# A change to a kernel

A Trainium2 kernel in raw Bass. Each change is traced through the code before it is run; then its result is given, and at the end why.

## The inputs

The reference program's inputs, by name, type and shape:

~~~text
x: float32 [64, 128, 256]
adj: int32 [64, 128, 128]
L0_gnn_attn_w: float32 [3, 512]
L0_gnn_attn_b: float32 [3]
L0_gnn_W1: float32 [3, 256, 1024]
L0_gnn_b1: float32 [3, 1024]
L0_gnn_W2: float32 [3, 1024, 256]
L0_gnn_b2: float32 [3, 256]
L0_gnn_g1: float32 [3, 256]
L0_gnn_beta1: float32 [3, 256]
L0_gnn_g2: float32 [3, 256]
L0_gnn_beta2: float32 [3, 256]
L1_gnn_W: float32 [256, 256]
L1_gnn_a: float32 [512, 1]
L2_gnn_weights: float32 [2, 256, 256]
L2_gnn_bias: float32 [16, 256]
L3_gnn_W: float32 [256, 256]
L3_gnn_b: float32 [256]
L3_gnn_attn: float32 [256, 256]
~~~

## The kernel

This version passes the check below. Parts that the changes do not touch are left out, as marked.

~~~python
import concourse.bass as bass
from concourse import mybir
from contextlib import ExitStack
F32, F16, BF16, I32 = mybir.dt.float32, mybir.dt.float16, mybir.dt.bfloat16, mybir.dt.int32
ALU, ACT, AX = mybir.AluOpType, mybir.ActivationFunctionType, mybir.AxisListType
B, N, D = 64, 128, 256
G = 4
NG = B // G
T = G * N
L = 3
KD = D // 128
H = 4 * D
KH = H // 128
STEPS = L * NG
EPS = 1e-5
SLOPE = 0.2
FAR = 9e15
# ... lines 18 to 23 stand in the diff
    with ctx:
        def sb(name, shape, dt=F32):
            return ctx.enter_context(nc.sbuf_tensor(name, shape, dt))
        def sem(name):
            return ctx.enter_context(nc.semaphore(name))
        mask = sb("mask", [128, NG, G, N], BF16)
        w1h = sb("w1h", [128, L, KD, H], F16)
        w1l = sb("w1l", [128, L, KD, H], F16)
        w2h = sb("w2h", [128, L, KH, D], F16)
        w2l = sb("w2l", [128, L, KH, D], F16)
        aw = sb("aw", [128, L, 2 * D])
        ab = sb("ab", [128, L])
        g1b = sb("g1b", [128, L, D])
        betab = sb("betab", [128, L, D])
        g2b = sb("g2b", [128, L, D])
        beta2b = sb("beta2b", [128, L, D])
        b1c = sb("b1c", [128, L, KH])
        g1c = sb("g1c", [128, L, KD])
        beta1c = sb("beta1c", [128, L, KD])
        gt = sb("gt", [128, 2, KH, T], F16)
        stage = gt[:, :, :, :].rearrange("p a k t -> p (a k t)").bitcast(F32)
        ht = sb("ht", [128, 2, KD, T], F16)
        g32 = sb("g32", [128, HB, T])
        z = sb("z", [128, G, D])
        z2 = sb("z2", [128, G, D])
        hb = sb("hb", [128, 2, G, D])
# ... lines 50 to 58 stand in the diff
        rinv = sb("rinv", [128, G])
        st1 = sb("st1", [128, G, 6])
        mv1 = sb("mv1", [128, G, 2])
        ve1 = sb("ve1", [128, G])
        rstd1 = sb("rstd1", [128, G])
        st2 = sb("st2", [128, G, 6])
        mv2 = sb("mv2", [128, G, 2])
        ve2 = sb("ve2", [128, G])
        rstd2 = sb("rstd2", [128, G])
        hid = bank[0:HB]
        ff = bank[3:5]
        agg = bank[5:7]
# ... lines 71 to 81 stand in the diff
        g1c_ready = sem("g1c_ready")
        w_split = sem("w_split")
        const_ready = sem("const_ready")
        init_chain = sem("init_chain")
        x_ready = sem("x_ready")
        cols_done = sem("cols_done")
# ... lines 88 to 107 left out
        gl_done = sem("gl_done")
        ff_ready = sem("ff_ready")
        ln2_chain = sem("ln2_chain")
        var2_ready = sem("var2_ready")
        rstd2_ready = sem("rstd2_ready")
        z2_ready = sem("z2_ready")
# ... lines 114 to 148 stand in the diff
        @block.gpsimd
        def _(eng):
            eng.memset(ident[:, :], 0.0).then_inc(init_chain, 1)
            eng.memset(half[:, :], -0.5).then_inc(const_ready, 1)
# ... lines 153 to 165 stand in the diff
            def root(var_ready, rstd_ready, ve, rstd, s):
                eng.wait_ge(var_ready, s + 1)
                eng.tensor_tensor(out=rstd[:, :], in0=ve[:, :], in1=half[:, :], op=ALU.pow).then_inc(rstd_ready, 1)
            def gain1(s, l):
                eng.wait_ge(z_ready, s + 1)
                eng.tensor_tensor(out=hb[:, s & 1, :, :], in0=z[:, :, :], in1=wide(g1b, l), op=ALU.mult)\
                   .then_inc(hb_chain, 1)
                eng.wait_ge(hb_chain, s + 2)
                eng.tensor_tensor(out=hb[:, s & 1, :, :], in0=hb[:, s & 1, :, :], in1=wide(betab, l), op=ALU.add)\
                   .then_inc(hb_ready, 1)
            def gain2(s, slot, l):
                eng.wait_ge(z2_ready, s + 1)
                eng.tensor_tensor(out=xs[:, slot, :, :], in0=z2[:, :, :], in1=wide(g2b, l), op=ALU.mult)\
                   .then_inc(x_chain, 1)
# ... lines 180 to 213 stand in the diff
                    ins = eng.activation(v[:, g, :], v[:, g, :], ACT.Exp, bias=nm[:, g:g + 1],
                                         accum_out=rs[:, g:g + 1])
                ins.then_inc(exp_done, 1)
            def heads(s):
                for k in range(KD):
                    eng.wait_ge(ht_ready, KD * s + k + 1)
                    eng.activation(ht[:, 0, k, :], agg[k][:, :], ACT.Copy).then_inc(hth_done, 1)
            def pt_copy(s):
                eng.wait_ge(pt_ready, s + 1)
                eng.activation(pts[:, :, :].rearrange("p g n -> p (g n)"), sp[:, :], ACT.Copy).then_inc(pt_copied, 1)
            def gelus(t, l, first=False, more=1):
                if not first:
                    eng.wait_ge(ff_ready, G * t)
                for m in range(KH):
                    eng.wait_ge(hid_ready, KH * t + m + 1)
                    if not (first and m < HB):
                        eng.wait_ge(gl_done, KH * t + reuse(m))
                    eng.activation(g32[:, m % HB, :], hid[m % HB][:, :], ACT.Gelu, scale=1.0 / WS,
                                   bias=b1c[:, l, m:m + 1]).then_inc(gelu_done, 1)
                    eng.wait_ge(gelu_done, KH * t + m + 1)
                    eng.activation(gt[:, 0, m, :], g32[:, m % HB, :], ACT.Copy).then_inc(gh_done, 1)
                    if m == PT_AT and more:
                        pt_copy(t + 1)
            exps(0)
            pt_copy(0)
            heads(0)
            exps(1)
            eng.wait_ge(b1_ready, L)
# ... lines 242 to 248 stand in the diff
            gelus(STEPS - 2, L - 1)
            heads(STEPS - 1)
            gelus(STEPS - 1, L - 1, more=0)
        @block.tensor
        def _(eng):
            def spread(s):
                eng.wait_ge(cols_done, 2 * G * (s + 1))
                for g in range(G):
                    ins = eng.transpose(sp[:, g * N:(g + 1) * N], sij[:, G + g:G + g + 1].to_broadcast([128, 128]),
                                        ident[:, :])
                ins.then_inc(spread_ready, 1)
            def turn(s):
                eng.wait_ge(exp_done, s + 1)
                for g in range(G):
                    ins = eng.transpose(sp[:, g * N:(g + 1) * N], v[:, g, :], ident[:, :])
                ins.then_inc(pt_ready, 1)
            def gather(s, slot, first=False):
                eng.wait_ge(pt_copied, s + 1)
                eng.wait_ge(x_ready, s + 1)
                if not first:
                    eng.wait_ge(htl_done, KD * s)
                for g in range(G):
# ... lines 271 to 280 stand in the diff
                eng.wait_ge(z_ready, s + 1)
                for k in range(KD):
                    for g in range(G):
                        ins = eng.transpose(agg[k][:, g * N:(g + 1) * N], z[:, g, k * 128:(k + 1) * 128], ident[:, :])
                    ins.then_inc(ht_ready, 1)
            def up(t, l, first, more):
                for m in range(KH):
                    if m == 0:
                        eng.wait_ge(htl_done, KD * (t + 1))
                    if not (first and m < HB):
                        eng.wait_ge(gelu_done, KH * t + reuse(m))
                    n = 0
                    for k in range(KD):
                        for w, a in ((w1h, 0), (w1h, 1), (w1l, 0)):
                            ins = eng.matmul(hid[m % HB][:, :], w[:, l, k, m * 128:(m + 1) * 128], ht[:, a, k, :],
# ... lines 296 to 300 left out
                    if m == AGG_AT and more >= 1:
                        gather(t + 1, (t + 1) & (NG - 1))
            def down(t, l, g, first=False):
                if g == 0:
                    eng.wait_ge(b1_ready, L) if first else eng.wait_ge(z2_ready, t)
                for k in range(KH):
                    eng.wait_ge(gh_done, KH * t + k + 1) if g == 0 else None
                    eng.wait_ge(gl_done, KH * t + k + 1) if g == 0 else None
                    for a, w in ((0, w2h), (0, w2l), (1, w2h)):
                        ins = eng.matmul(pair(ff, g), gt[:, a, k, g * N:(g + 1) * N], w[:, l, k, :],
# ... lines 311 to 322 stand in the diff
                up(t, l, first, more)
                for g in range(G):
                    down(t, l, g, first)
                    if g == 1 and more >= 2:
# ... lines 327 to 334 stand in the diff
            step(STEPS - 2, L - 1, more=1)
# ... lines 336 to 373 stand in the diff
                    for a in range(2):
                        if not first or g:
                            eng.wait_ge(cols_done, 2 * G * s + 2 * g + a - 1)
                        ins = eng.scalar_tensor_tensor(out=junk[:, a, :], in0=xs[:, slot, g, :], scalar=1.0,
                                                       in1=aw[:, l, a * D:(a + 1) * D], op0=ALU.mult, op1=ALU.mult,
                                                       accum_out=sij[:, a * G + g:a * G + g + 1])
                        ins.then_inc(cols_done, 1)
            def scores(s, l):
                eng.wait_ge(cols_done, 2 * G * (s + 1))
                eng.wait_ge(spread_ready, s + 1)
                eng.scalar_tensor_tensor(out=v[:, :, :], in0=sp[:, :].rearrange("p (g n) -> p g n", g=G),
                                         scalar=ab[:, l:l + 1] if isinstance(l, int) else ab[:, bass.ds(l, 1)],
                                         in1=sij[:, 0:G].unsqueeze(2).to_broadcast([128, G, N]),
                                         op0=ALU.add, op1=ALU.add).then_inc(score_chain, 1)
            def scores_end(s, slot):
                eng.wait_ge(score_chain, 3 * s + 1)
                eng.scalar_tensor_tensor(out=v[:, :, :], in0=v[:, :, :], scalar=SLOPE, in1=v[:, :, :],
                                         op0=ALU.mult, op1=ALU.max).then_inc(score_chain, 1)
                eng.wait_ge(score_chain, 3 * s + 2)
                eng.tensor_tensor(out=v[:, :, :], in0=v[:, :, :], in1=mask[:, slot, :, :], op=ALU.add)\
# ... lines 394 to 399 left out
            def moments(zt, st, mv, ve, chain, base, var_ready):
# ... lines 401 to 407 left out
                eng.tensor_scalar(ve[:, 0:G - 1], mv[:, 0:G - 1, 1], EPS, None, ALU.add)
                eng.bn_aggr(mv[:, G - 1, :], st[:, G - 1, :]).then_inc(chain, 1)
                eng.wait_ge(chain, base + 2 * G + 2)
                eng.tensor_scalar(ve[:, G - 1:G], mv[:, G - 1:G, 1], EPS, None, ALU.add).then_inc(var_ready, 1)
            def gathered(s, slot, graphs=range(G), first=False):
                if not first and 0 in graphs:
# ... lines 414 to 416 left out
                for g in graphs:
                    eng.wait_ge(agg_ready, G * s + g // 2 * 2 + 2)
                    eng.scalar_tensor_tensor(out=z[:, g, :], in0=pair(agg, g), scalar=rinv[:, g:g + 1],
                                             in1=xs[:, slot, g, :], op0=ALU.mult, op1=ALU.add).then_inc(ln1_chain, 1)
            def norm1(s):
                moments(z, st1, mv1, ve1, ln1_chain, (2 * G + 2) * s, var1_ready)
            def norm1_end(s):
                eng.wait_ge(rstd1_ready, s + 1)
                for g in range(G):
                    ins = eng.tensor_scalar(z[:, g, :], z[:, g, :], mv1[:, g, 0:1], rstd1[:, g:g + 1],
                                            ALU.subtract, ALU.mult)
                ins.then_inc(z_ready, 1)
            def head_low(s):
                for k in range(KD):
                    eng.wait_ge(hth_done, KD * s + k + 1)
                    eng.tensor_tensor(out=ht[:, 1, k, :], in0=agg[k][:, :], in1=ht[:, 0, k, :], op=ALU.subtract)\
                       .then_inc(htl_done, 1)
            def gelu_low(t, m):
                eng.wait_ge(gh_done, KH * t + m + 1)
                eng.tensor_tensor(out=gt[:, 1, m, :], in0=g32[:, m % HB, :], in1=gt[:, 0, m, :], op=ALU.subtract)\
                   .then_inc(gl_done, 1)
            def residual2(t, i, first=False):
                if i == 0:
                    eng.wait_ge(hb_ready, t + 1)
                    if not first:
                        eng.wait_ge(x_stored, t)
                eng.wait_ge(ff_ready, G * t + 2 * i + 2)
                eng.scalar_tensor_tensor(out=z2[:, 2 * i:2 * i + 2, :].rearrange("p g d -> p (g d)"),
                                         in0=ff[i][:, :], scalar=1.0 / WS,
                                         in1=hb[:, t & 1, 2 * i:2 * i + 2, :].rearrange("p g d -> p (g d)"),
                                         op0=ALU.mult, op1=ALU.add).then_inc(ln2_chain, 2)
            def norm2(t):
                moments(z2, st2, mv2, ve2, ln2_chain, (2 * G + 2) * t, var2_ready)
            def norm2_end(t):
                eng.wait_ge(rstd2_ready, t + 1)
                for g in range(G):
                    ins = eng.tensor_scalar(z2[:, g, :], z2[:, g, :], mv2[:, g, 0:1], rstd2[:, g:g + 1],
# ... lines 454 to 461 stand in the diff
            norm1_end(0)
            head_low(0)
            cols(1, 1, 0)
            scores(1, 0)
            scores_end(1, 1)
            for l in range(L):
                shift(l)
            def step(t, first=False, more=2):
                if not first:
                    residual2(t - 1, 1)
                    norm2(t - 1)
                gelu_low(t, 0)
                gelu_low(t, 1)
                if not first:
                    norm2_end(t - 1)
                for m in range(2, KH):
                    if m == KH - 1 and more >= 1:
                        gathered(t + 1, (t + 1) & (NG - 1), (0,))
                    gelu_low(t, m)
                    if m >= KH - 1 - G and m < KH - 1 and more >= 2:
                        cols(t + 2, (t + 2) & (NG - 1), layer(t + 2), [m - (KH - 1 - G)])
                    if m == KH - 3 and more >= 1:
                        recip(t + 1)
                if more >= 1:
                    gathered(t + 1, (t + 1) & (NG - 1), range(1, G))
                    norm1(t + 1)
                if more >= 2:
                    scores(t + 2, layer(t + 2))
                if more >= 1:
                    norm1_end(t + 1)
                if more >= 2:
                    scores_end(t + 2, (t + 2) & (NG - 1))
                if more >= 1:
                    head_low(t + 1)
                residual2(t, 0, first)
            step(0, first=True)
            with eng.Fori(1, STEPS - 2) as t:
                step(t)
            step(STEPS - 2, more=1)
            step(STEPS - 1, more=0)
            residual2(STEPS - 1, 1)
            norm2(STEPS - 1)
            norm2_end(STEPS - 1)
# ... lines 505 to 507 left out
def other_networks(nc, xs, ident, half, bank, x, adj, w1g, a1g, w2g, bias, w3, b3_down, attn3, out):
    ctx = ExitStack()
    with ctx:
        def sb(name, shape, dt=F32):
            return ctx.enter_context(nc.sbuf_tensor(name, shape, dt))
        sems = {}
        def sem(name):
            sems[name] = ctx.enter_context(nc.semaphore(name))
            return sems[name]
# ... lines 517 to 526 left out
        adji = sb("adji2", [128, 2, G, N], I32)
        lab = sb("lab", [128, 4, G, N], BF16)
# ... lines 529 to 533 left out
        mkf = sb("mkf", [128, G, N], BF16)
        vf = sb("vf", [128, G, N])
        left = sb("left", [128, G, N])
# ... lines 537 to 541 left out
        ptf = sb("ptf", [128, G, N])
# ... lines 543 to 556 left out
        mkb = sb("mkb", [128, G, N], BF16)
        vb = sb("vb", [128, G, N])
# ... lines 559 to 562 left out
        ptb = sb("ptb", [128, G, N])
# ... lines 564 to 568 left out
        class Norm:
            def __init__(self, name):
# ... lines 571 to 575 left out
                self.shift = sb(name + "_shift", [128, G])
# ... lines 577 to 581 left out
                self.shift_ready = sem(name + "_shift_ready")
# ... lines 583 to 592 left out
        par_in = sem("par2_in")
        const_ready = sem("const2_ready")
        init_chain = sem("init2_chain")
# ... lines 596 to 598 left out
        adj_in = [sem(f"adj2_in{i}") for i in range(2)]
# ... lines 600 to 638 left out
        def steps(eng, step):
            for i in range(-3, 3):
                step(i, i % 2)
            with eng.Fori(0, (NG - 6) // 2) as h:
                step(2 * h + 3, 1)
                step(2 * h + 4, 0)
            for i in range(NG - 3, NG + 1):
                step(i, i % 2)
        def there(s):
            return not isinstance(s, int) or 0 <= s < NG
        @block.sync
        def _(eng):
            for dst, src in (
                (wf[:, :, :], w1g.rearrange("(k p) o -> p k o", p=128)),
                (ab2[:, :, :], a1g.partition_broadcast(128)),
# ... lines 654 to 657 left out
            ):
                eng.dma_start(dst, src).then_inc(par_in, 16)
            eng.wait_ge(const_ready, 1)
            for c in range(4):
                eng.dma_start(biasm[32 * c:32 * c + 4, :], bias[c]).then_inc(par_in, 16)
            def load(s, b):
                eng.dma_start(adji[:, b, :, :], adj[s].rearrange("g i j -> i g j")).then_inc(adj_in[b], 16)
# ... lines 665 to 674 left out
            with eng.Fori(0, (NG - 6) // 2) as h:
# ... lines 676 to 680 left out
            for s in range(NG - 6, NG):
                store(s)
            eng.wait_ge(out_done, 16 * NG)
        @block.gpsimd
        def _(eng):
            eng.memset(biasm[:, :], 0.0).then_inc(const_ready, 1)
            eng.memset(pick[:, :, :], 0.0).then_inc(pick_chain, 1)
            eng.tensor_copy(identb[:, :], ident[:, :]).then_inc(const_ready, 1)
            eng.wait_ge(pick_chain, 1)
            eng.affine_select(out=pick[:, :, :], in_=pick[:, :, :], compare_op=ALU.not_equal, fill=1.0,
                              base=0, pattern=[[1, 4], [-1, 32]], channel_multiplier=0).then_inc(const_ready, 1)
            def root(n, s, shift=False):
                if there(s):
# ... lines 694 to 696 left out
                    if shift:
                        eng.tensor_scalar(n.drop[:, :], n.mv[:, :, 0], -1.0, None, ALU.mult)\
# ... lines 699 to 701 left out
                        eng.tensor_tensor(out=n.shift[:, :], in0=n.drop[:, :], in1=n.rstd[:, :], op=ALU.mult)\
                           .then_inc(n.shift_ready, 1)
            def enter(s, b):
                if there(s):
                    eng.wait_ge(adj_in[b], 16 * (s // 2 + 1) if isinstance(s, int) else ((s >> 1) + 1) * 16)
                    wait(eng, n1.done, s)
                    wait(eng, bscores, s - 3)
                    eng.tensor_copy(lab[:, s & 3, :, :], adji[:, b, :, :]).then_inc(lab_ready, 1)
                    eng.wait_ge(x_in[b], 16 * (s // 2 + 1) if isinstance(s, int) else ((s >> 1) + 1) * 16)
                    eng.tensor_tensor(out=r1[:, :, :], in0=xin[:, b, :, :], in1=xs[:, s, :, :], op=ALU.add)\
                       .then_inc(r1_ready, 1)
            def add_pos(s, total, total_ready, pos, pos_ready, raw):
                if there(s):
                    eng.wait_ge(total_ready, s + 1)
                    eng.wait_ge(pos_ready, s + 1)
                    eng.tensor_tensor(out=total[:, :, :], in0=total[:, :, :], in1=pos[:, :, :], op=ALU.add)\
                       .then_inc(raw, 1)
            def step(i, own):
                root(n3, i)
                enter(i + 3, 1 - own)
                add_pos(i - 1, y, bsum, posb, bpos, y_raw)
                root(n2, i + 1)
                root(n1, i + 3, shift=True)
                root(n4, i - 1, shift=True)
                add_pos(i + 2, r2, fsum, posf, fpos, u2_raw)
            steps(eng, step)
        @block.scalar
        def _(eng):
            eng.wait_ge(par_in, 16 * 10)
            def banks_out(s, banks, ready, dst, done, bias_col=None):
                if there(s):
                    for k in range(2):
                        eng.wait_ge(ready, 2 * s + k + 1)
                        if bias_col is None:
                            eng.activation(dst(k), banks[k][:, :], ACT.Copy).then_inc(done, 1)
# ... lines 737 to 739 left out
            def one_out(s, src, ready, dst, done):
                if there(s):
                    eng.wait_ge(ready, s + 1)
                    eng.activation(dst, src, ACT.Copy).then_inc(done, 1)
            def exps(s, vt, nm, rs, scores_ready, done):
                if there(s):
                    eng.wait_ge(scores_ready, s + 1)
                    for g in range(G):
                        ins = eng.activation(vt[:, g, :], vt[:, g, :], ACT.Exp, bias=nm[:, g:g + 1],
                                             accum_out=rs[:, g:g + 1])
                    ins.then_inc(done, 1)
# ... lines 751 to 760 left out
            def elu_alone(s):
                if there(s):
# ... lines 763 to 772 left out
                    eng.activation(flat(negb), flat(negb), ACT.Exp, scale=-1.0).then_inc(bexpn, 1)
            def normed(s, n, src, dst, readers, graphs=range(G)):
                if there(s):
                    eng.wait_ge(n.shift_ready, s + 1)
# ... lines 777 to 783 left out
            def step(i, own):
                banks_out(i + 2, fp, u1_turned, lambda k: u1t[:, k, :], u1t_done)
                normed(i - 2, n4, y, y, [], (2, 3))
                one_out(i + 1, mp[0][:, :].bitcast(BF16)[:, 0:T], lab_turned, labt[:, :], labt_done)
                elu_alone(i - 1)
                banks_out(i + 2, fp, wh_ready, lambda k: half_of(wh, k), wh_done)
                banks_out(i, bp, u3_turned, lambda k: u3t[:, k, :], u3t_done)
                one_out(i + 2, fs[:, 0:2 * G], ec_ready, ec[:, :], ec_done)
                banks_out(i, bp, hht_ready, lambda k: hht[:, k, :], hht_done, bc)
                one_out(i + 1, mp[1][:, :], cnt_ready, cnt[:, :], cnt_done)
                exps(i + 2, vf, nmf, rsf, fscores, fexp)
                banks_out(i, bp, hat_ready, lambda k: hat[:, k, :], hat_done)
                banks_out(i + 1, mp, u2_turned, lambda k: u2t[:, k, :], u2t_done)
                one_out(i + 2, fs[:, :], fturn, flat(ptf), fturn_done)
                banks_out(i, bp, hh_ready, lambda k: half_of(hh, k), hh_done)
                exps(i, vb, nmb, rsb, bscores, bexp)
                elu(i + 2, fp, fagg, rif, fri, posf, fpos, negf, fneg, fexpn, u2_raw)
                one_out(i, bs[:, :], bturn, flat(ptb), bturn_done)
                normed(i + 3, n1, r1, u1[1 - own], [(fsum, i + 2), (u1_turned, 2 * (i + 2))])
                normed(i - 1, n4, y, y, [], (0, 1))
# ... lines 804 to 806 left out
        def _(eng):
            eng.wait_ge(par_in, 16 * 10)
            eng.wait_ge(const_ready, 3)
# ... lines 810 to 857 left out
            def gather(s, pt, pt_done, feats, feats_done, feats_count, banks, ready, graphs=range(G)):
                if there(s):
                    eng.wait_ge(pt_done, s + 1)
                    eng.wait_ge(feats_done, feats_count)
                    for g in graphs:
                        eng.matmul(pair(banks, g), pt[:, g, :], feats[:, g, :], start=True, stop=True)\
                           .then_inc(ready, 1)
# ... lines 865 to 908 left out
            def step(i, own):
                f, m, b = i + 2, i + 1, i
                gather(b - 1, ptb, bturn_done, hh, hh_done, 2 * b, bp, bagg, (0, 1))
                turn_features(f, u1[own], n1.done, fp, u1_turned, fpos, f)
                gather(b - 1, ptb, bturn_done, hh, hh_done, 2 * b, bp, bagg, (2, 3))
                turn_labels(m)
                project(f)
                turn_features(b, u3[own], n3.done, bp, u3_turned, bpos, b)
                score_columns(f)
                across(b, 0, wb, u3t, u3t_done, hht_ready)
                spread(f)
                across(b, 1, wb, u3t, u3t_done, hht_ready)
                count(m)
                across(b, 0, wat, hht, hht_done, hat_ready)
                across(b, 1, wat, hht, hht_done, hat_ready)
                if there(m):
                    eng.wait_ge(labt_done, m + 1)
                    eng.wait_ge(cnt_done, m + 1)
                turn_features(m, u2, n2.done, mp, u2_turned, r3_ready, 2 * m)
                back_scores(b)
                turn_probs(f, vf, ftop, fs, fturn)
                turn_back(b)
                gather(f, ptf, fturn_done, wh, wh_done, 2 * f + 2, fp, fagg)
                mid(m, 0)
                turn_probs(b, vb, bexp, bs, bturn)
                mid(m, 1)
            steps(eng, step)
        @block.vector
        def _(eng):
            eng.wait_ge(par_in, 16 * 10)
            eng.tensor_tensor(out=flat(wm), in0=wm2[:, 0, :, :].rearrange("p k o -> p (k o)"),
                              in1=wm2[:, 1, :, :].rearrange("p k o -> p (k o)"), op=ALU.add).then_inc(wa_ready, 1)
# ... lines 941 to 946 left out
            def moments(s, n, src, ready):
                if there(s):
                    eng.wait_ge(ready, s + 1)
                    base = (G + 2) * s
                    for g in range(G):
                        if g:
                            eng.wait_ge(n.chain, base + g)
                        eng.bn_stats(n.st[:, g, :], src[:, g, :]).then_inc(n.chain, 1)
# ... lines 955 to 979 left out
            def front_scores(s):
                if there(s):
# ... lines 982 to 985 left out
                    src = ec[:, :].rearrange("p (g c) -> p g c", c=2)[:, :, 0:1].to_broadcast([128, G, N])
                    eng.tensor_tensor(out=vf[:, :, :], in0=fs[:, :].rearrange("p (g n) -> p g n", g=G),
                                      in1=src, op=ALU.add).then_inc(fchain, 1)
                    eng.wait_ge(fchain, 4 * s + 2)
                    eng.scalar_tensor_tensor(out=vf[:, :, :], in0=vf[:, :, :], scalar=SLOPE, in1=vf[:, :, :],
                                             op0=ALU.mult, op1=ALU.max).then_inc(fchain, 1)
                    eng.wait_ge(fchain, 4 * s + 3)
                    eng.scalar_tensor_tensor(out=vf[:, :, :], in0=mkf[:, :, :], scalar=FAR / 3e38, in1=vf[:, :, :],
                                             op0=ALU.mult, op1=ALU.add).then_inc(fchain, 1)
# ... lines 995 to 1026 left out
            def less_one(s, neg, expn, base, dst, sum_ready, readers=()):
                if there(s):
# ... lines 1029 to 1031 left out
                    eng.scalar_tensor_tensor(out=flat(dst), in0=flat(neg), scalar=-1.0, in1=flat(base),
                                             op0=ALU.add, op1=ALU.add).then_inc(sum_ready, 1)
            def mid_sum(s):
                if there(s):
                    for k in range(2):
                        eng.wait_ge(mout, 2 * s + k + 1)
                        eng.scalar_tensor_tensor(out=half_of(r3, k), in0=half_of(u2, k), scalar=2.0,
                                                 in1=mp[k][:, :], op0=ALU.mult, op1=ALU.add).then_inc(r3_ready, 1)
            def back_softmax(s):
                if there(s):
# ... lines 1042 to 1046 left out
                    eng.tensor_tensor(out=vb[:, :, :], in0=mkb[:, :, :],
                                      in1=bs[:, :].rearrange("p (g n) -> p g n", g=G), op=ALU.add).then_inc(bchain, 1)
                    eng.wait_ge(bchain, 2 * s + 2)
                    eng.tensor_reduce(nmb[:, :], vb[:, :, :], AX.X, ALU.max, negate=True).then_inc(bscores, 1)
            def back_recip(s):
                if there(s):
# ... lines 1053 to 1055 left out
                    eng.tensor_scalar(rib_less[:, :], rib[:, :], -1.0, None, ALU.mult).then_inc(bri, 1)
            def step(i, own):
                f, m, b = i + 2, i + 1, i
                if there(b):
                    eng.wait_ge(r3_ready, 2 * b + 2)
                moments(b, n3, r3, n2.done)
                hots(m, 0)
                normed(b, n3, r3, u3[own], [(bsum, b - 1), (u3_turned, 2 * b - 2)])
                hots(m, 1)
                hots(m, 2)
                less_one(b - 1, negb, bexpn, u3[1 - own], y, bsum, [(out_done, 16 * (b - 1))])
                hots(m, 3)
                moments(m, n2, r2, u2_raw)
                front_scores(f)
                normed(m, n2, r2, u2, [(r3_ready, 2 * m), (u2_turned, 2 * m)])
                largest(f)
                back_softmax(b)
                moments(f + 1, n1, r1, r1_ready)
                negatives(f, fp, fagg, rif, fri, negf, fneg)
                back_recip(b)
                moments(b - 1, n4, y, y_raw)
                less_one(f, negf, fexpn, u1[own], r2, fsum, [(n2.done, f)])
                mid_sum(m)
            steps(eng, step)
def layer(s):
    return s // NG if isinstance(s, int) else (s >> (NG.bit_length() - 1)).with_bounds(min_val=0, max_val=L - 1)
# ... lines 1082 to 1084 left out
def build(nc, x, adj, first, others, out):
    with (
        nc.sbuf_tensor("xs", [128, NG, G, D], F32) as xs,
        nc.sbuf_tensor("ident", [128, 128], F32) as ident,
        nc.sbuf_tensor("half", [128, G], F32) as half,
        ExitStack() as ctx,
    ):
        bank = [ctx.enter_context(nc.psum_tensor(f"bank{i}", [128, T], F32)) for i in range(8)]
        first_network(nc, xs, ident, half, bank, x, adj, *first)
        other_networks(nc, xs, ident, half, bank, x, adj, *others, out)
def kernel(**inputs):
# ... lines 1096 to 1112 left out
    adj = give("adj", (NG, G, N, N))
    first = [give("L0_gnn_attn_w"), give("L0_gnn_attn_b"), give("L0_gnn_W1"), down("L0_gnn_b1"), give("L0_gnn_W2"),
# ... lines 1115 to 1125 left out
~~~

## The check

Each version is built for the chip and then run in the instruction-level simulator with its race detector on. The run must end, and the outputs must be finite and agree with the reference within bounds. A version can fail by a data race, a semaphore race, a deadlock, NaN or inf, wrong values, a read of memory that it has not written, or a refusal by the build. The simulator fills memory that was never written with NaN and refuses most reads of bytes that still belong to an earlier tile.

## Change 1, to the kernel above

~~~diff
--- before.py
+++ after.py
@@ -18,6 +18,8 @@
 WS = 64.0
 HB = 3
 PT_AT = 2
+NG_FIRST = 4
+PIECES = 4 * (L - 1)
 AGG_AT = 6
 def first_network(nc, xs, ident, half, bank, x, adj, attn_w, attn_b, w1, b1_down, w2, b2, g1, beta1, g2, beta2, g1_down, beta1_down):
     ctx = ExitStack()
@@ -50,9 +52,15 @@
         v = sb("v", [128, G, N])
         pts = sb("pts", [128, G, N])
         junk = sb("junk", [128, 2, D])
-        junk_b2 = hb[:, 0, 0:3, :]
-        adji = z[:, :, :].rearrange("p g d -> p (g d)").rearrange("p (b g n) -> p b g n", b=2, g=G).bitcast(I32)
-        edge = z2[:, 0:2, :].rearrange("p a (b n) -> p (a b) n", b=2)
+        junk_b2 = g32[:, 0:L, 0:D]
+        adji = [t[:, :, :].rearrange("p g d -> p (g d)").rearrange("p (b g n) -> p b g n", b=2, g=G).bitcast(I32)
+                for t in (z, z2)]
+        edge = ht[:, 0, :, :].rearrange("p k t -> p (k t)").bitcast(F32).rearrange("p (g n) -> p g n", g=G)
+        last_w1 = hb[:, :, :, :].rearrange("p b g d -> p (b g d)")
+        late = sb("late", [128, KD, H])
+        late_adj = sb("late_adj", [128, G, N], I32)
+        late_edge = sb("late_edge", [128, G, N], BF16)
+        off_diag = sb("off_diag", [128, N], BF16)
         sij = sb("sij", [128, 2 * G])
         nm = sb("nm", [128, G])
         rs = sb("rs", [128, G])
@@ -71,11 +79,21 @@
         sp = bank[7]
         def pair(banks, g):
             return banks[g // 2][:, (g % 2) * D:(g % 2 + 1) * D]
-        par_in = sem("par_in")
+        cols_in = sem("cols_in")
+        cut_in = sem("cut_in")
+        gain_in = sem("gain_in")
+        late_in = [sem(f"late_in{i}") for i in range(2)]
+        last_in = sem("last_in")
+        late_high = sem("late_high")
+        late_chain = sem("late_chain")
+        late_low = sem("late_low")
+        late_adj_in = sem("late_adj_in")
+        late_adj_used = sem("late_adj_used")
+        late_mask_chain = sem("late_mask_chain")
         w_in = [sem(f"w_in{i}") for i in range(2)]
         x_in = [sem(f"x_in{i}") for i in range(2)]
         adj_in = [sem(f"adj_in{i}") for i in range(2)]
-        adj_used = sem("adj_used")
+        mask_chain = sem("mask_chain")
         w_used = sem("w_used")
         shift_ready = sem("shift_ready")
         b1_ready = sem("b1_ready")
@@ -114,35 +132,58 @@
         x_chain = sem("x_chain")
         x_stored = sem("x_stored")
         block = ctx.enter_context(nc.Block())
+        def piece_place(p):
+            return p // 2 % (L - 1) + 1, p >= 2 * (L - 1), p % 2
+        def piece_of(p):
+            l, second, half_ = piece_place(p)
+            if not second:
+                return w1[l, 128 * half_:128 * (half_ + 1), :]
+            return w2[l, 512 * half_:512 * (half_ + 1), :].rearrange("(k p) d -> p k d", p=128)
+        def halves_of(p):
+            l, second, half_ = piece_place(p)
+            if not second:
+                return w1h[:, l, half_, :], w1l[:, l, half_, :], g1c[:, l, half_:half_ + 1]
+            return tuple(w[:, l, half_ * (KH // 2):(half_ + 1) * (KH // 2), :].rearrange("p k d -> p (k d)")
+                         for w in (w2h, w2l)) + (WS,)
         @block.sync
         def _(eng):
-            def load_w(l):
-                eng.dma_start(stage[:, 0:2048].rearrange("p (k h) -> p k h", k=KD),
-                              w1[l].rearrange("(k p) h -> p k h", p=128)).then_inc(w_in[0], 16)
-                eng.dma_start(stage[:, 2048:4096].rearrange("p (k d) -> p k d", k=KH),
-                              w2[l].rearrange("(k p) d -> p k d", p=128)).then_inc(w_in[1], 16)
-            def load_adj(g, b):
-                eng.dma_start(adji[:, b, :, :], adj[g].rearrange("g i j -> i g j")).then_inc(adj_in[b], 16)
             def load_x(g, b):
                 eng.dma_start(xs[:, g, :, :], x[g].rearrange("g n d -> n g d")).then_inc(x_in[b], 16)
-            load_w(0)
-            load_adj(0, 0)
-            load_adj(1, 1)
+            def load_adj(b):
+                for i in range(2):
+                    eng.dma_start(adji[b][:, i, :, :], adj[2 * b + i].rearrange("g i j -> i g j"))\
+                       .then_inc(adj_in[b], 16)
+            def load_late_adj(g):
+                eng.dma_start(late_adj[:, :, :], adj[g].rearrange("g i j -> i g j")).then_inc(late_adj_in, 16)
             load_x(0, 0)
+            load_adj(0)
+            eng.dma_start(stage[:, 0:2048].rearrange("p (k h) -> p k h", k=KD),
+                          w1[0].rearrange("(k p) h -> p k h", p=128)).then_inc(w_in[0], 16)
+            eng.dma_start(stage[:, 2048:4096].rearrange("p (k d) -> p k d", k=KH),
+                          w2[0].rearrange("(k p) d -> p k d", p=128)).then_inc(w_in[1], 16)
             load_x(1, 1)
-            for g in range(2, NG):
-                eng.wait_ge(adj_used, g - 1)
-                load_adj(g, g % 2)
-            for l in range(1, L):
-                eng.wait_ge(w_used, (KD + 1) * l)
-                eng.wait_ge(w_split, (KD + 1) * l)
-                eng.wait_ge(shift_ready, l)
-                load_w(l)
+            load_adj(1)
+            for k in range(KD):
+                eng.dma_start(late[:, k, :], w1[1, 128 * k:128 * (k + 1), :]).then_inc(late_in[k], 16)
+            eng.dma_start(last_w1.rearrange("p (k h) -> p k h", k=KD),
+                          w1[2].rearrange("(k p) h -> p k h", p=128)).then_inc(last_in, 16)
+            load_late_adj(NG_FIRST)
             for g in range(NG):
                 eng.wait_ge(x_in[g % 2], 16 * (g // 2 + 1))
                 eng.sem_inc(x_ready, 1)
                 if g + 2 < NG:
                     load_x(g + 2, g % 2)
+            for g in range(NG_FIRST + 1, NG):
+                eng.wait_ge(late_adj_used, g - NG_FIRST)
+                load_late_adj(g)
+                piece = g - NG_FIRST + 1
+                if piece < PIECES:
+                    eng.wait_ge(late_low, piece - 1)
+                    if piece == 2:
+                        eng.wait_ge(shift_ready, 2)
+                    eng.dma_start(late[:, piece % 2, :] if piece < 2 * KD else
+                                  late[:, piece % 2, :].rearrange("p (k d) -> p k d", d=D),
+                                  piece_of(piece)).then_inc(late_in[piece % 2], 16)
             with eng.Fori(NG, STEPS) as s:
                 eng.wait_ge(x_stored, s - (NG - 1))
                 eng.sem_inc(x_ready, 1)
@@ -153,13 +194,13 @@
             eng.wait_ge(init_chain, 1)
             eng.affine_select(out=ident[:, :], in_=ident[:, :], compare_op=ALU.not_equal, fill=1.0,
                               base=0, pattern=[[-1, 128]], channel_multiplier=1).then_inc(const_ready, 1)
-            for tile, src in ((aw, attn_w), (g1b, g1), (betab, beta1), (junk_b2, b2), (g2b, g2), (beta2b, beta2)):
-                eng.dma_start(tile[:, :, :], src.partition_broadcast(128)).then_inc(par_in, 16)
-            eng.dma_start(ab[:, :], attn_b.partition_broadcast(128)).then_inc(par_in, 16)
-            for tile, src in ((b1c, b1_down), (g1c, g1_down), (beta1c, beta1_down)):
-                eng.dma_start(tile[:, :, :], src).then_inc(par_in, 16)
-            eng.wait_ge(par_in, 16 * 10)
-            eng.tensor_tensor(out=betab[:, :, :], in0=betab[:, :, :], in1=junk_b2[:, :, :], op=ALU.add)\
+            eng.wait_ge(const_ready, 2)
+            eng.tensor_scalar(off_diag[:, :], ident[:, :], -1.0, 1.0, ALU.mult, ALU.add).then_inc(init_chain, 1)
+            for tile, src in ((g1b, g1), (betab, beta1), (junk_b2, b2), (g2b, g2), (beta2b, beta2)):
+                eng.dma_start(tile[:, :, :] if tile is not junk_b2 else tile, src.partition_broadcast(128))\
+                   .then_inc(gain_in, 16)
+            eng.wait_ge(gain_in, 16 * 5)
+            eng.tensor_tensor(out=betab[:, :, :], in0=betab[:, :, :], in1=junk_b2, op=ALU.add)\
                .then_inc(hb_chain, 1)
             def wide(t, l):
                 return t[:, l, :].unsqueeze(1).to_broadcast([128, G, D])
@@ -180,34 +221,66 @@
                 eng.wait_ge(x_chain, s + 1)
                 eng.tensor_tensor(out=xs[:, slot, :, :], in0=xs[:, slot, :, :], in1=wide(beta2b, l), op=ALU.add)\
                    .then_inc(x_stored, 1)
+            def late_low_half(p):
+                high, low, scale = halves_of(p)
+                eng.wait_ge(late_high, p + 1)
+                eng.tensor_scalar(late[:, p % 2, :], late[:, p % 2, :], scale, None, ALU.mult).then_inc(late_chain, 1)
+                eng.wait_ge(late_chain, p + 1)
+                eng.tensor_tensor(out=low, in0=late[:, p % 2, :], in1=high, op=ALU.subtract).then_inc(late_low, 1)
+            def late_mask(n):
+                eng.wait_ge(late_adj_in, 16 * (n + 1))
+                eng.wait_ge(init_chain, 2)
+                eng.tensor_scalar(late_edge[:, :, :], late_adj[:, :, :], 0.0, None, ALU.is_gt)\
+                   .then_inc(late_adj_used, 1)
+                eng.wait_ge(late_adj_used, n + 1)
+                eng.tensor_scalar(late_edge[:, :, :], late_edge[:, :, :], 1.0, FAR, ALU.subtract, ALU.mult)\
+                   .then_inc(late_mask_chain, 1)
+                eng.wait_ge(late_mask_chain, 2 * n + 1)
+                eng.tensor_tensor(out=mask[:, n + NG_FIRST, :, :], in0=late_edge[:, :, :],
+                                  in1=off_diag[:, :].unsqueeze(1).to_broadcast([128, G, N]), op=ALU.mult)\
+                   .then_inc(late_mask_chain, 1)
             root(var1_ready, rstd1_ready, ve1, rstd1, 0)
+            eng.wait_ge(shift_ready, L)
             gain1(0, 0)
-            def step(t, first=False, last=False):
+            def step(t, first=False, last=False, masks=False, piece=None):
                 if not first:
                     u = t - 1
                     root(var2_ready, rstd2_ready, ve2, rstd2, u)
                     gain2(u, u & (NG - 1), layer(u))
+                if masks:
+                    late_mask(t - 1)
+                if piece is not None:
+                    late_low_half(piece)
                 if not last:
                     s = t + 1
                     root(var1_ready, rstd1_ready, ve1, rstd1, s)
                     gain1(s, layer(s))
             step(0, first=True)
-            with eng.Fori(1, STEPS - 1) as t:
+            for t in range(1, NG - NG_FIRST + 1):
+                step(t, masks=True, piece=t - 1 if t <= PIECES else None)
+            with eng.Fori(NG - NG_FIRST + 1, STEPS - 1) as t:
                 step(t)
             step(STEPS - 1, last=True)
             root(var2_ready, rstd2_ready, ve2, rstd2, STEPS - 1)
             gain2(STEPS - 1, NG - 1, L - 1)
         @block.scalar
         def _(eng):
+            eng.dma_start(aw[:, :, :], attn_w.partition_broadcast(128)).then_inc(cols_in, 16)
+            eng.dma_start(ab[:, :], attn_b.partition_broadcast(128)).then_inc(cols_in, 16)
+            for tile, src in ((g1c, g1_down), (beta1c, beta1_down), (b1c, b1_down)):
+                eng.dma_start(tile[:, :, :], src).then_inc(cut_in, 16)
             eng.wait_ge(g1c_ready, 1)
-            for l in range(L):
-                eng.wait_ge(w_in[0], 16 * (l + 1))
-                for k in range(KD):
-                    eng.activation(w1h[:, l, k, :], stage[:, H * k:H * (k + 1)], ACT.Copy,
-                                   scale=g1c[:, l, k:k + 1]).then_inc(w_used, 1)
-                eng.wait_ge(w_in[1], 16 * (l + 1))
-                eng.activation(w2h[:, l, :, :].rearrange("p k h -> p (k h)"), stage[:, KD * H:2 * KD * H],
-                               ACT.Copy, scale=WS).then_inc(w_used, 1)
+            eng.wait_ge(w_in[0], 16)
+            for k in range(KD):
+                eng.activation(w1h[:, 0, k, :], stage[:, H * k:H * (k + 1)], ACT.Copy,
+                               scale=g1c[:, 0, k:k + 1]).then_inc(w_used, 1)
+            eng.wait_ge(w_in[1], 16)
+            eng.activation(w2h[:, 0, :, :].rearrange("p k h -> p (k h)"), stage[:, KD * H:2 * KD * H],
+                           ACT.Copy, scale=WS).then_inc(w_used, 1)
+            def late_high_half(p):
+                high, low, scale = halves_of(p)
+                eng.wait_ge(late_in[p % 2], 16 * (p // 2 + 1))
+                eng.activation(high, late[:, p % 2, :], ACT.Copy, scale=scale).then_inc(late_high, 1)
             def exps(s):
                 eng.wait_ge(scores_ready, s + 1)
                 for g in range(G):
@@ -242,7 +315,13 @@
             gelus(0, 0, first=True)
             heads(1)
             exps(2)
-            with eng.Fori(1, STEPS - 2) as t:
+            late_high_half(0)
+            for t in range(1, PIECES):
+                gelus(t, layer(t))
+                late_high_half(t)
+                heads(t + 1)
+                exps(t + 2)
+            with eng.Fori(PIECES, STEPS - 2) as t:
                 gelus(t, layer(t))
                 heads(t + 1)
                 exps(t + 2)
@@ -271,10 +350,12 @@
                     eng.matmul(pair(agg, g), pts[:, g, :], xs[:, slot, g, :], start=True, stop=True)\
                        .then_inc(agg_ready, 1)
             def shift(l):
-                eng.wait_ge(w_in[0], 16 * (l + 1))
+                tile = (stage, late[:, :, :].rearrange("p k h -> p (k h)"), last_w1)[l]
+                for ready in ((w_in[0],), late_in, (last_in,))[l]:
+                    eng.wait_ge(ready, 16)
                 for m in range(KH):
                     for k in range(KD):
-                        ins = eng.matmul(ff[0][:, KH * l + m:KH * l + m + 1], stage[:, H * k + 128 * m:H * k + 128 * (m + 1)],
+                        ins = eng.matmul(ff[0][:, KH * l + m:KH * l + m + 1], tile[:, H * k + 128 * m:H * k + 128 * (m + 1)],
                                          beta1c[:, l, k:k + 1], start=(k == 0), stop=(k == KD - 1))
                 ins.then_inc(shift_ready, 1)
             def heads(s):
@@ -311,12 +392,13 @@
                                          start=(k == 0 and a == 0 and w is w2h), stop=(k == KH - 1 and a == 1))
                 ins.then_inc(ff_ready, 1)
             eng.wait_ge(const_ready, 2)
-            eng.wait_ge(par_in, 16 * 10)
-            for l in range(L):
-                shift(l)
+            eng.wait_ge(cut_in, 16 * 3)
+            shift(0)
             spread(0)
+            shift(1)
             turn(0)
             gather(0, 0, first=True)
+            shift(2)
             heads(0)
             spread(1)
             def step(t, l, first=False, more=2):
@@ -327,8 +409,8 @@
                         spread(t + 2)
                     if g == G - 2 and more >= 1:
                         heads(t + 1)
-            eng.wait_ge(w_used, (KD + 1) * L)
-            eng.wait_ge(w_split, (KD + 1) * L)
+            eng.wait_ge(w_used, KD + 1)
+            eng.wait_ge(w_split, KD + 1)
             step(0, 0, first=True)
             with eng.Fori(1, STEPS - 2) as t:
                 step(t, layer(t))
@@ -336,38 +418,34 @@
             step(STEPS - 1, L - 1, more=0)
         @block.vector
         def _(eng):
-            def low_halves(l):
+            def low_halves():
                 for k in range(KD):
-                    eng.wait_ge(w_used, (KD + 1) * l + k + 1)
-                    eng.scalar_tensor_tensor(out=w1l[:, l, k, :], in0=stage[:, H * k:H * (k + 1)],
-                                             scalar=g1c[:, l, k:k + 1], in1=w1h[:, l, k, :],
+                    eng.wait_ge(w_used, k + 1)
+                    eng.scalar_tensor_tensor(out=w1l[:, 0, k, :], in0=stage[:, H * k:H * (k + 1)],
+                                             scalar=g1c[:, 0, k:k + 1], in1=w1h[:, 0, k, :],
                                              op0=ALU.mult, op1=ALU.subtract).then_inc(w_split, 1)
-                eng.wait_ge(w_used, (KD + 1) * (l + 1))
-                eng.scalar_tensor_tensor(out=w2l[:, l, :, :].rearrange("p k h -> p (k h)"),
+                eng.wait_ge(w_used, KD + 1)
+                eng.scalar_tensor_tensor(out=w2l[:, 0, :, :].rearrange("p k h -> p (k h)"),
                                          in0=stage[:, KD * H:2 * KD * H], scalar=WS,
-                                         in1=w2h[:, l, :, :].rearrange("p k h -> p (k h)"),
+                                         in1=w2h[:, 0, :, :].rearrange("p k h -> p (k h)"),
                                          op0=ALU.mult, op1=ALU.subtract).then_inc(w_split, 1)
+            def first_mask(g):
+                eng.wait_ge(adj_in[g // 2], 32)
+                if g:
+                    eng.wait_ge(mask_chain, 2 * g)
+                eng.scalar_tensor_tensor(out=edge, in0=adji[g // 2][:, g % 2, :, :], scalar=0.0,
+                                         in1=ident[:, :].unsqueeze(1).to_broadcast([128, G, N]),
+                                         op0=ALU.is_gt, op1=ALU.max).then_inc(mask_chain, 1)
+                eng.wait_ge(mask_chain, 2 * g + 1)
+                eng.tensor_scalar(mask[:, g, :, :], edge, 1.0, FAR, ALU.subtract, ALU.mult).then_inc(mask_chain, 1)
             def shift(l):
                 eng.wait_ge(shift_ready, l + 1)
                 eng.tensor_tensor(out=b1c[:, l, :], in0=b1c[:, l, :], in1=ff[0][:, KH * l:KH * (l + 1)], op=ALU.add)\
                    .then_inc(b1_ready, 1)
-            eng.wait_ge(par_in, 16 * 10)
+            eng.wait_ge(cut_in, 16 * 3)
             eng.tensor_scalar(g1c[:, :, :], g1c[:, :, :], WS, None, ALU.mult).then_inc(g1c_ready, 1)
-            eng.wait_ge(g1c_ready, 1)
-            low_halves(0)
             eng.wait_ge(const_ready, 2)
-            for g in range(NG):
-                eng.wait_ge(adj_in[g % 2], 16 * (g // 2 + 1))
-                if g:
-                    eng.wait_ge(init_chain, g + 1)
-                eng.scalar_tensor_tensor(out=edge, in0=adji[:, g % 2, :, :], scalar=0.0,
-                                         in1=ident[:, :].unsqueeze(1).to_broadcast([128, G, N]),
-                                         op0=ALU.is_gt, op1=ALU.max).then_inc(adj_used, 1)
-                eng.wait_ge(adj_used, g + 1)
-                eng.tensor_scalar(mask[:, g, :, :], edge, 1.0, FAR, ALU.subtract, ALU.mult).then_inc(init_chain, 1)
-            for l in range(1, L):
-                low_halves(l)
-            eng.wait_ge(init_chain, NG + 1)
+            eng.wait_ge(cols_in, 32)
             def cols(s, slot, l, graphs=range(G), first=False):
                 eng.wait_ge(x_ready, s + 1)
                 for g in graphs:
@@ -454,8 +532,14 @@
                                             ALU.subtract, ALU.mult)
                 ins.then_inc(z2_ready, 1)
             cols(0, 0, 0, first=True)
+            first_mask(0)
             scores(0, 0)
+            eng.wait_ge(mask_chain, 2)
             scores_end(0, 0)
+            for g in range(1, NG_FIRST):
+                first_mask(g)
+            low_halves()
+            eng.wait_ge(mask_chain, 2 * NG_FIRST)
             recip(0)
             gathered(0, 0, first=True)
             norm1(0)
~~~

### Trace

1. Hunks in order.
 - Constants: NG_FIRST=4 and PIECES=8 are added.
 - Buffers: `junk_b2` moves from `hb` to `g32`. `adji` becomes two views, on `z` and `z2`. `edge` moves from `z2` to `ht[:,0]`. `last_w1` is a view of `hb`. New are `late`, `late_adj`, `late_edge`, `off_diag`.
 - Semaphores: `par_in` splits into `cols_in`, `cut_in`, `gain_in`. `late_*`, `last_in` and `mask_chain` are added; `adj_used` goes.
 - Sync: loads are reordered, with a late adjacency and weight loop.
 - GpSimd: `off_diag`, `late_low_half`, `late_mask`, a wait on `shift_ready` L, and peeled steps 1..12.
 - Scalar: small DMAs, layer 0 halves only, `late_high_half`, and peeled steps 1..7.
 - Tensor: the three shifts use three sources, interleaved with `spread` and `turn`.
 - Vector: `first_mask` for 4 slots, `low_halves` for layer 0.

2. View sizes. `z` holds 4*256=1024 fp32 = 2*4*128. `ht[:,0]` holds 2*512 F16 = 2048 bytes = 512 fp32 = 4*128. `hb` holds 2048 fp32 = KD*H. `g32[:,0:3,0:256]` matches `[128,L,D]`. Every view fits its bytes, and `bitcast` acts on contiguous runs.

3. Space, bytes per partition. mask 16384; w1h+w1l 24576; w2h+w2l 24576; aw 6144; four gain tiles 12288; gt 16384; ht 4096; g32 6144; z+z2 8192; hb 8192; v, pts, junk 6144. That is 133120. xs 65536, ident 512 and half 16 give 199184. The small tiles (ab 12, b1c 96, g1c and beta1c 48, sij 32, nm/rs/rinv 48, the two moment sets 160 each) add 556: 199740. New: late 8192, late_adj 2048, late_edge 1024, off_diag 256 = 11520. Total 211260. The Trainium skill gives about 208 KiB usable, 212992. Slack is about 1,550 bytes, and rounding some seventeen small tiles up to 32 bytes costs under 200. It fits.

4. Does DVE read `g1c` too early, now that its own `wait_ge(g1c_ready, 1)` is gone? `low_halves` waits `w_used` 1. ACT increments that after its own `wait_ge(g1c_ready, 1)`, so the scaled values are complete. GpSimd reads `g1c` after `late_high` 1, which is also downstream of ACT. `cols_in` totals 32, `cut_in` 48 and `gain_in` 80, and each wait takes the full total. `b1c` and `beta1c` have `cut_in` before their DVE and PE uses.

5. First masks. `adj_in[0]` and `adj_in[1]` each get two DMAs and are waited at 32. g=0: `mask_chain` 0→1, wait 1, →2. g=1 waits 2, then 3, 4; g=3 ends at 8. `scores_end(0)` comes after the wait on 2. `z` is first overwritten by `gathered(0)`, after `wait_ge(mask_chain, 2 * NG_FIRST)`; `z2` later still. `edge` in `ht` is overwritten by ACT `heads(0)`, which needs `ht_ready`, then `z_ready`, then DVE work past that same wait. Ordered.

6. `junk_b2` in `g32`: can ACT's first gelu overwrite it before GpSimd's add reads it? The gelu needs `hid_ready`, PE needs `htl_done`, which DVE raises after `norm1_end(0)`, and `norm1_end(0)` waits `rstd1_ready` 1. `root` for step 0 follows the add on GpSimd. The Trainium skill says each Q7 core starts instruction N+1 only after its share of N, and an instruction completes when all eight are done, so the pow completing implies the add completed. `gain1(0)` also waits `hb_chain` 2, covering the add's output `betab`.

7. `last_w1` in `hb`: written by one DMA, read by PE `shift(2)` after `last_in` 16. GpSimd writes `hb` after `wait_ge(shift_ready, L)`. PE reaches shift 3 through `spread(0)` and `turn(0)`, which need DVE `cols(0)`, `scores(0)` and ACT `exps(0)`; none needs `gain1`. No cycle.

8. PSUM bank 3: do PE `shift(1)` or `shift(2)` write while DVE `shift(0)` reads? DVE's shifts follow `head_low(0)`, which needs PE `heads(0)`, issued after `shift(2)`. Matmuls complete in program order, so all three are done. Each column finishes its k pair before the next start flag clears bits, so no partial sum is lost.

9. Stage in `gt`: gelus write it after `hid_ready`. PE `step(0)` first waits `w_used` 3 and `w_split` 3, so every layer 0 reader is finished.

10. Pieces. p=0,1 are w1 layer 1; 2,3 w1 layer 2; 4,5 w2 layer 1; 6,7 w2 layer 2. Sync at g=5 issues piece 2 after `late_low` 1 and `shift_ready` 2; at g=10 piece 7 after `late_low` 6. Buffer p%2 last held piece p-2, whose low half makes `late_low` p-1: exact. GpSimd scales `late[:,0]` in place only after `gain1(0)`'s `shift_ready` L, so PE's raw read is safe, and after `late_high`. `late_chain` p+1 covers the in-place result. Shapes are `[128,1024]` both ways, and w2 row blocks of 512 match k groups of 4.

11. Can pieces deadlock? Middle: ACT t=6 wants `late_in[0]` 64, piece 6, sent at g=9 after `late_low` 5, made in GpSimd step 5 from ACT's piece 4 at t=4. Last: ACT t=7 wants piece 7, needing `late_adj_used` 6 and `late_low` 6, both GpSimd step 6, using ACT's piece 5. First: GpSimd step 1 wants `late_high` 1, after ACT `exps(2)`, which needs DVE step 0 and only GpSimd step 0. Every dependency points backward.

12. Late masks. n=0: `late_adj_in` 16, `late_adj_used` 1, `late_mask_chain` 1 then 2, slot 4. n=11: t=12, slot 15, load g=15 after `late_adj_used` 11. Reads of slot t+3 come in DVE step t+1; the write precedes `root` for s=t+1, which DVE step t awaits in `norm1_end`. `late_edge` is overwritten next time only after GpSimd's `gain1` has waited `z_ready`, which DVE raises after the `rstd1_ready` that `root` makes behind the last read. Values are 0 or -FAR off the diagonal and zero on it, matching the old formula. `off_diag` is guarded by `init_chain` 2, and its `ident` input by `const_ready` 2.

13. Layer 1 weights are first used at step 16. GpSimd's last low half is in step 8 and ACT's last high half at t=7; both lead through later `rstd1_ready` and `gelu_done` to PE. Sync gives `x_ready` 1..16 before its late loop. `x_ready` 17 comes after `late_adj_used` 11 and is first needed by DVE step 14.

14. New operands on GpSimd are all SBUF; int32 input compares into BF16. Semaphore reuse on `late_in` is safe: each next DMA follows the consumer of the previous count.

15. No fault is found on the printed lines. The riskiest access is the in-place scaling of `late[:,0]`, which PE `shift(1)` also reads raw; `eng.wait_ge(shift_ready, L)` closes it. Remaining doubt lies in the slack of about 1,550 bytes and the partial `ht` bitcast. The forecast is a pass.

Verdict before the run: it passes the check (chance of passing: 84 in 100).

### Result

The version passed the check.

## Why change 1 passed

A near version deadlocked:

~~~text
DeadlockException: Deadlock detected!
simulate(): machine quiescent with 22 timeline(s) still parked — deadlock:
  core 0 I-111: parked on SemWait { wait: SyncWait { sync_type: semaphore, id: 110, ant_name: Some("late_adj_used"), wait_mode: sem_ge_imm, wait_value: Some(1), wait_reg: None }, receive_overhead_ns: 0 }
  core 0 I-1300: parked on SemWait { wait: SyncWait { sync_type: semaphore, id: 119, ant_name: Some("w_used"), wait_mode: sem_ge_imm, wait_value: Some(9), wait_reg: None }, receive_overhead_ns: 12 }
[cut]
~~~

From that version to this one:

~~~diff
--- before.py
+++ after.py
@@ -410,5 +410,5 @@
                     if g == G - 2 and more >= 1:
                         heads(t + 1)
-            eng.wait_ge(w_used, (KD + 1) * L)
+            eng.wait_ge(w_used, KD + 1)
             eng.wait_ge(w_split, KD + 1)
             step(0, 0, first=True)
~~~

The likeliest place to break is the count that TensorE awaits before its first `step(0, 0, first=True)`. The original kernel raised `w_used` in a loop over `L`: `KD` copies for `w1h` and one for `w2h` per layer, so 3 × 3 = 9. The new ScalarE code raises it only for layer 0, by 2 + 1 = 3. Layers 1 and 2 pass through `late_high_half`, which raises `late_high`. Nothing else printed raises `w_used`.

`eng.wait_ge(w_used, KD + 1)` asks for exactly those 3. The near version kept `(KD + 1) * L`, and its message shows I-1300 parked on `w_used` with `wait_value: Some(9)`, a value that no printed increment can reach.

The other printed wait fits as a consequence. `late_adj_used` at 1 matches Sync's `eng.wait_ge(late_adj_used, g - NG_FIRST)` for g = 5. Its first increment is in GpSimd's `late_mask(0)`, behind `root(var2_ready, ...)` for step 0. That needs `residual2`, hence `ff_ready` from the TensorE matmuls that never started. The rest of the message is cut, so this chain is read from the code.

The rule comes from the code and the message: a wait must not exceed the sum of the increments that can precede it.

The trace in hindsight. The forecast was right. Step 9 decided it: "first waits `w_used` 3 and `w_split` 3". It used the wait to protect `stage` and did not set it against the number of increments, though step 1 had noted that ScalarE now makes "layer 0 halves only"; the recount gives 2 + 1 = 3. Step 15 ranked the in-place scaling of `late[:,0]` as the riskiest access and did not name this count.

The pass settles, for the builder and the simulator, both open doubts of step 15: the slack of about 1,550 bytes and the `ht` bitcast. No chip run is shown.

To carry over. When a change moves some iterations of a loop to another semaphore, recount the old semaphore's remaining increments and compare every wait on it with that sum, waits on other engines included.
